# A change to a kernel

A Trainium2 kernel in raw Bass. Each change is traced through the code before it is run; then its result is given, and at the end why.

## The inputs

From the reference program:

~~~python
kernel_name = 'mk_decoder_postln_d4_seqx_r8_5c126a'
~~~

The reference program's inputs, by name, type and shape:

~~~text
x: float32 [8, 128, 128]
ctx_768: float32 [8, 77, 96]
mask_BxS_bf1: bool [8, 128]
mask_BxS2_bf1: bool [8, 77]
L0_attn_Wq: float32 [128, 128]
L0_attn_Wk: float32 [128, 128]
L0_attn_Wv: float32 [128, 128]
L0_xattn_Wq: float32 [128, 1024]
L0_xattn_Wk: float32 [96, 1024]
L0_xattn_Wv: float32 [96, 1024]
L0_xattn_Wo: float32 [1024, 128]
L0_xattn_bo: float32 [128]
L0_ffn_W1: float32 [128, 512]
L0_ffn_b1: float32 [512]
L0_ffn_A1: float32 [3, 128, 8]
L0_ffn_B1: float32 [3, 8, 512]
L0_ffn_R1: float32 [128, 3]
L0_ffn_W2: float32 [512, 128]
L0_ffn_b2: float32 [128]
L0_ffn_A2: float32 [3, 512, 8]
L0_ffn_B2: float32 [3, 8, 128]
L0_ffn_R2: float32 [512, 3]
L1_attn_qkv_w: float32 [384, 128]
L1_attn_qkv_b: float32 [384]
L1_attn_proj_w: float32 [128, 128]
L1_attn_proj_b: float32 [128]
L1_xattn_Wq: float32 [128, 1024]
L1_xattn_Wk: float32 [96, 1024]
L1_xattn_Wv: float32 [96, 1024]
L1_xattn_Wo: float32 [1024, 128]
L1_xattn_bo: float32 [128]
L1_ffn_clip_x: float32 [1]
L1_ffn_clip_down: float32 [1]
L1_ffn_w_gate: float32 [352, 128]
L1_ffn_w_up: float32 [352, 128]
L1_ffn_w_down: float32 [128, 352]
L2_attn_Wq: float32 [128, 128]
L2_attn_Wk: float32 [128, 128]
L2_attn_Wv: float32 [256, 128]
L2_attn_Wg: float32 [256, 128]
L2_attn_Wo: float32 [128, 256]
L2_attn_g_norm_w: float32 [64]
L2_xattn_Wq: float32 [128, 128]
L2_xattn_Wk: float32 [96, 128]
L2_xattn_Wv: float32 [96, 128]
L2_xattn_W_film_in: float32 [128, 256]
L2_xattn_b_film_in: float32 [256]
L2_xattn_W_film_out: float32 [128, 256]
L2_xattn_b_film_out: float32 [256]
L2_xattn_g_norm_in: float32 [128]
L2_xattn_b_norm_in: float32 [128]
L2_xattn_g_norm_out: float32 [128]
L2_xattn_b_norm_out: float32 [128]
L2_xattn_g_ffn: float32 [128]
L2_xattn_b_ffn: float32 [128]
L2_xattn_W1: float32 [128, 512]
L2_xattn_b1: float32 [512]
L2_xattn_W2: float32 [512, 128]
L2_xattn_b2: float32 [128]
L2_xattn_log_dt: float32 [128]
L2_xattn_A_re: float32 [128, 64]
L2_xattn_A_im: float32 [128, 64]
L2_xattn_C_re: float32 [128, 64]
L2_xattn_C_im: float32 [128, 64]
L2_xattn_D_skip: float32 [128]
L2_xattn_mod_gate: float32 []
L2_ffn_Wg: float32 [16, 128]
L2_ffn_We_gate: float32 [16, 64, 128]
L2_ffn_We_up: float32 [16, 64, 128]
L2_ffn_We_down: float32 [16, 128, 64]
L2_ffn_Ws_gate: float32 [256, 128]
L2_ffn_Ws_up: float32 [256, 128]
L2_ffn_Ws_down: float32 [128, 256]
L2_ffn_Wsg: float32 [1, 128]
L3_attn_wq: float32 [128, 128]
L3_attn_wk: float32 [128, 128]
L3_attn_wv: float32 [128, 128]
L3_attn_wo: float32 [128, 128]
L3_xattn_Wq: float32 [128, 512]
L3_xattn_Wk: float32 [96, 512]
L3_xattn_Wv: float32 [96, 512]
L3_xattn_Wo: float32 [512, 128]
L3_xattn_bo: float32 [128]
L3_ffn_W_r: float32 [128, 128]
L3_ffn_W_k: float32 [128, 128]
L3_ffn_W_v: float32 [128, 128]
L3_ffn_mu_r: float32 [128]
L3_ffn_mu_k: float32 [128]
~~~

## The kernel

This version passes the check below. Parts that the changes do not touch are left out, as marked.

~~~python
from contextlib import ExitStack
import concourse.bass as bass
from concourse import mybir
F32 = mybir.dt.float32
ALU = mybir.AluOpType
ACT = mybir.ActivationFunctionType
AX = mybir.AxisListType.X
B, S, D = 8, 128, 128
SK, DC = 77, 96
SLOTS = range(4)
HALVES = B // len(SLOTS)
GH = 8
# ... lines 13 to 33 left out
LATE = {
# ... lines 35 to 38 left out
    "l2x_maskf": (128, 616), "l2x_tmaskf": (128, 8),
    "l2f_wr": (128, 17), "l2f_gate": (128, 1280), "l2f_up": (128, 1280), "l2f_down": (128, 1280),
    "l2f_sel": (17, 1280),
    "l3a_w": (128, 512), "l3a_wv": (128, 128), "l3a_wo": (128, 128), "l3a_cos": (128, 128),
# ... lines 43 to 49 stand in the diff
COL = {n: i for i, n in enumerate([
    "l0x_bo", "l1x_bo", "l3x_bo", "l1a_bp", "clip_x", "clip_down", "g_in", "b_in", "g_ffn", "b_ffn",
    "g_out", "b_out", "b2", "gate", "mu_r", "mu_k", "log_dt", "d_skip"])}
LOAD_ORDER = [
    ["cols", "l0a_w", "ident", "center", "mean", "ones_row"],
    ["l0x_wq", "l0x_wk", "l0x_wv", "l0x_wo"],
    ["l0f_ar1", "l0f_w1", "l0f_b1", "l0f_ar2", "l0f_w2", "l0f_b2"],
# ... lines 57 to 63 stand in the diff
    ["l3x_wq", "l3x_wk", "l3x_wv", "l3x_wo"],
    ["l3f_w"],
]
LOAD_NAMES = ["l0a", "l0x", "l0f", "l1a", "l1x", "l1f", "l2a", "l2x", "l2f", "l3a", "l3x", "l3f"]
LOAD_LAST = ["l2f", "l3a", "l3x", "l3f"]
def st_norm(p):
    return f"pe:{p}cent act:{p}sq pe:{p}var act:{p}lnv act:{p}rstd dve:{p}x".split()
# ... lines 71 to 103 left out
def st_film():
    top = [f"dve:l2x.{n}{r}" for r in range(TOP_K // 8) for n in ("top", "cut")]
    return ["pe:l2x.qk", "pe:l2x.v", "act:l2x.qc", "dve:l2x.kc", "pe:l2x.scores", "dve:l2x.vc", "dve:l2x.scaled",
            "pool:l2x.work", *top, *"""dve:l2x.nmax act:l2x.exp dve:l2x.picked dve:l2x.sum
            dve:l2x.rsum dve:l2x.rmean dve:l2x.probs dve:l2x.mean pe:l2x.meanT act:l2x.meanTc pe:l2x.ct act:l2x.ctc
# ... lines 109 to 115 stand in the diff
    steps = """pe:l2f.route dve:l2f.nmax act:l2f.exp act:l2f.expw dve:l2f.w1 dve:l2f.w dve:l2f.top dve:l2f.two
        dve:l2f.cut dve:l2f.sel dve:l2f.sum dve:l2f.rsum dve:l2f.gates pe:l2f.gT act:l2f.gTc""".split()
    for g in range(5):
        steps += [f"pe:l2f.gu{g}", f"act:l2f.silu{g}", f"dve:l2f.u{g}", f"dve:l2f.hw{g}"]
# ... lines 120 to 129 left out
class Events:
# ... lines 131 to 139 left out
        self.last = {}
    def rank(self, name):
        return self.ranks[name]
    def value(self, eng, n, s):
        return (n + s // 4 * self.total[eng]) * (16 if eng == "sp" else 1)
    def after(self, name, s):
        eng, n = self.where[name]
        return self.sems[eng][s % 4], self.value(eng, n, s)
    def done(self, name, s):
        eng, n = self.where[name]
        assert self.last.get((eng, s), 0) == n - 1, f"{name} is out of order"
        self.last[eng, s] = n
        return self.sems[eng][s % 4], 16 if eng == "sp" else 1
# ... lines 153 to 168 left out
class Memory:
    def __init__(self, nc, ctx):
        def sb(name, shape):
            return ctx.enter_context(nc.sbuf_tensor(name, shape, F32))
# ... lines 173 to 180 left out
        self.toeplitz = self.early[:, :].rearrange("p (d t) -> p d t", d=D)
        self.x_all = sb("x_all", [128, B, S])
        self.ctx_all = sb("ctx_all", [DC, B, SK])
        self.carried = sb("carried", [128, B, 384])
        self.work = sb("work", [128, 4, 3176])
        self.y = HALVES * [sb(f"y{s}", [128, S]) for s in SLOTS]
        self.sq = HALVES * [sb(f"sq{s}", [128, S]) for s in SLOTS]
        self.rstd = HALVES * [sb(f"rstd{s}", [128, S]) for s in SLOTS]
        self.x = [self.x_all[:, b, :] for b in range(B)]
        self.ctx = [self.ctx_all[:, b, :] for b in range(B)]
# ... lines 191 to 203 stand in the diff
        mm, tr = nc.tensor.matmul, nc.tensor.transpose
        V = nc.vector
        G = nc.gpsimd
        ident = W["ident"]
        loaded = {n: ctx.enter_context(nc.semaphore(f"loaded_{n}")) for n in ["inputs", *LOAD_NAMES]}
        count = {n: 16 * len(g) for n, g in zip(LOAD_NAMES, LOAD_ORDER)}
        count["inputs"] = 16 * 2
# ... lines 211 to 217 stand in the diff
        nums = [q.num for v in sems.values() for q in v]
        cleared = range(min(nums), max(nums) + 1)
        assert len(cleared) == len(nums)
        def A(s):
            return M.ps[s][:, 0, :]
        def Bk(s):
            return M.ps[s][:, 1, :]
        def wk(s, a, n, rows=128):
            return M.work[0:rows, s % 4, a:a + n]
        def sm(s, a, n, rows=128):
            return M.small[s][0:rows, a:a + n]
        def bc(ap, shape):
            return ap.broadcast_to(shape)
# ... lines 231 to 240 left out
        def norm_pe(pe, E, s, p, y):
            yield E.rank(p + "cent")
            pe.wait_ge(*E.after(y, s))
            mm(A(s)[:, 0:128], W["center"], M.y[s][:, :], start=True, stop=True).then_inc(*E.done(p + "cent", s))
            yield E.rank(p + "var")
            pe.wait_ge(*E.after(p + "sq", s))
            mm(A(s)[:, 128:256], W["mean"], M.sq[s][:, :], start=True, stop=True).then_inc(*E.done(p + "var", s))
# ... lines 248 to 261 left out
        def l0a_pe(pe, E, s):
# ... lines 263 to 276 left out
            tr(Bk(s)[:, 128:256], wk(s, 384, 128), ident).then_inc(*E.done("l0a.probsT", s))
# ... lines 278 to 281 left out
        def l0a_act(act, E, s):
            yield E.rank("l0a.qkv")
            act.wait_ge(*E.after("l0a.proj", s))
            act_fn(wk(s, 0, 384), A(s)[:, 0:384], ACT.Copy).then_inc(*E.done("l0a.qkv", s))
# ... lines 286 to 291 left out
            act_fn(wk(s, 512, 128), Bk(s)[:, 128:256], ACT.Copy).then_inc(*E.done("l0a.probsTc", s))
        def l0a_dve(dve, E, s):
            yield E.rank("l0a.max")
            dve.wait_ge(*E.after("l0a.logits", s))
            V.tensor_reduce(sm(s, 0, 1), Bk(s)[:, 0:128], AX, ALU.max, negate=True).then_inc(*E.done("l0a.max", s))
# ... lines 297 to 306 left out
        def cross_pe(pe, E, s, p, heads, x):
# ... lines 308 to 356 left out
            pe.wait_ge(*E.after(f"{p}.{heads // GH - 1}.out", s))
# ... lines 358 to 362 left out
        def cross_act(act, E, s, p, heads):
            for g in range(heads // GH):
# ... lines 365 to 367 left out
                act_fn(wk(s, 0, 512), A(s), ACT.Copy).then_inc(*E.done(q + "qc", s))
                yield E.rank(q + "vc")
                act.wait_ge(*E.after(q + "v", s))
                act_fn(wk(s, 1024, 512, SK), A(s)[0:SK, :], ACT.Copy).then_inc(*E.done(q + "vc", s))
# ... lines 372 to 377 left out
                act_fn(wk(s, 0, 512, SK), A(s)[0:SK, :], ACT.Copy).then_inc(*E.done(q + "probsTa", s))
                yield E.rank(q + "out")
                act.wait_ge(*E.after(q + "av", s))
                act_fn(wk(s, 2152 + g * 512, 512), A(s), ACT.Copy).then_inc(*E.done(q + "out", s))
        def cross_dve(dve, E, s, p, heads):
            for g in range(heads // GH):
# ... lines 384 to 391 left out
                V.tensor_reduce(r3(sm(s, 0, GH), 2), scores, AX, ALU.max).then_inc(*E.done(q + "max", s))
# ... lines 393 to 399 left out
                V.tensor_reduce(sm(s, 8, GH), r3(probs, GH), AX, ALU.add).then_inc(*E.done(q + "sum", s))
# ... lines 401 to 418 left out
        def mole_pe(pe, E, s, x):
            if s == 0:
                pe.wait_ge(loaded["l0f"], count["l0f"])
            for k, chunks, at in (("1", 1, 0), ("2", 4, 128)):
# ... lines 423 to 426 left out
                for c in range(chunks):
                    src = M.x[s][:, :] if k == "1" else wk(s, 160 + c * 128, 128)
# ... lines 429 to 432 left out
                tr(Bk(s)[0:25, 256:384], wk(s, 0, 25), ident).then_inc(*E.done(q + "zT", s))
# ... lines 434 to 447 left out
        def mole_act(act, E, s):
            for k in "12":
# ... lines 450 to 457 left out
                act_fn(wk(s, 32, 128, 25), Bk(s)[0:25, 256:384], ACT.Copy).then_inc(*E.done(q + "zTc", s))
# ... lines 459 to 462 left out
        def mole_dve(dve, E, s, x):
            for k in "12":
# ... lines 465 to 469 left out
                V.tensor_reduce(sm(s, 0, 1), gz[:, 24:27], AX, ALU.max, negate=True).then_inc(*E.done(q + "max", s))
# ... lines 471 to 516 left out
        def flow_act(act, E, s):
# ... lines 518 to 532 left out
            act_fn(wk(s, 1152, 256), A(s)[:, 0:256], ACT.Copy).then_inc(*E.done("l1a.kvTc", s))
        def flow_dve(dve, E, s, x):
# ... lines 535 to 542 left out
            V.tensor_reduce(sm(s, 0, 2), r3(wk(s, 0, 256), 2), AX, ALU.add).then_inc(*E.done("l1a.sums", s))
# ... lines 544 to 559 left out
            V.tensor_reduce(sm(s, 4, 2), r3(wk(s, 640, 256), 2), AX, ALU.add).then_inc(*E.done("l1a.sums2", s))
# ... lines 561 to 577 left out
            V.tensor_reduce(sm(s, 8, 1), wk(s, 896, 128), AX, ALU.max, negate=True).then_inc(*E.done("l1a.srcmax", s))
# ... lines 579 to 586 left out
            V.tensor_scalar(sm(s, 10, 1), sm(s, 9, 1), 1.0 / S, None, ALU.mult).then_inc(*E.done("l1a.srcn", s))
# ... lines 588 to 617 left out
        def ffn_up_dve(dve, E, s):
# ... lines 619 to 631 left out
            V.tensor_tensor(M.carried[:, s, :], wk(s, 128, 384), Bk(s)[:, 0:384], ALU.mult).then_inc(*E.done("l1f.h", s))
# ... lines 633 to 658 left out
        def ret_pe(pe, E, s, x):
# ... lines 660 to 668 left out
            mm(Bk(s), M.x[s][:, :], W["l2a_vg"], start=True, stop=True).then_inc(*E.done("l2a.vg", s))
# ... lines 670 to 682 left out
            tr(A(s)[:, 128:256], wk(s, 2432, 128), ident).then_inc(*E.done("l2a.ogT", s))
# ... lines 684 to 688 left out
        def ret_act(act, E, s):
            yield E.rank("l2a.vgc")
            act.wait_ge(*E.after("l2a.vg", s))
            act_fn(wk(s, 768, 512), Bk(s), ACT.Copy).then_inc(*E.done("l2a.vgc", s))
# ... lines 693 to 706 left out
            act_fn(wk(s, 2560, 256), A(s)[:, 0:256], ACT.Copy).then_inc(*E.done("l2a.ogTc", s))
# ... lines 708 to 722 left out
        def ret_dve(dve, E, s, x):
# ... lines 724 to 728 left out
            V.tensor_tensor(wk(s, 1280, 512), A(s), W["l2a_decay"], ALU.mult).then_inc(*E.done("l2a.decayed", s))
            yield E.rank("l2a.ms")
            dve.wait_ge(*E.after("l2a.sq", s))
            V.tensor_reduce(sm(s, 0, 4), r3(wk(s, 1792, 256), 4), AX, ALU.add).then_inc(*E.done("l2a.ms", s))
# ... lines 733 to 744 left out
        def ret_pool(pool, E, s):
# ... lines 746 to 755 left out
            G.tensor_tensor(wk(s, 2048, 256), wk(s, 2048, 256), W["l2a_gn"], ALU.mult).then_inc(*E.done("l2a.gw", s))
        def film_pe(pe, E, s, x):
# ... lines 758 to 762 left out
            mm(A(s)[:, 128:128 + SK], W["l2x_wk"], M.ctx[s][:, :], start=True, stop=True).then_inc(*E.done("l2x.qk", s))
            yield E.rank("l2x.v")
            mm(Bk(s)[0:SK, 0:128], M.ctx[s][:, :], W["l2x_wv"], start=True, stop=True).then_inc(*E.done("l2x.v", s))
# ... lines 766 to 771 left out
            pe.wait_ge(*E.after("l2x.mean", s))
            tr(Bk(s)[0:SK, 128:256], wk(s, 1308, SK), ident).then_inc(*E.done("l2x.meanT", s))
# ... lines 774 to 785 left out
            yield E.rank("l2x.cent")
            mm(Bk(s)[:, 0:128], W["center"], M.x[s][:, :], start=True, stop=True).then_inc(*E.done("l2x.cent", s))
            yield E.rank("l2x.var")
            pe.wait_ge(*E.after("l2x.sq", s))
# ... lines 790 to 796 stand in the diff
            act_fn(wk(s, 0, 128), A(s)[:, 0:128], ACT.Copy).then_inc(*E.done("l2x.qc", s))
            yield E.rank("l2x.exp")
            act.wait_ge(*E.after("l2x.nmax", s))
            for h in range(4):
# ... lines 801 to 804 left out
            act_fn(wk(s, 1385, 128, SK), Bk(s)[0:SK, 128:256], ACT.Copy).then_inc(*E.done("l2x.meanTc", s))
            yield E.rank("l2x.ctc")
            act.wait_ge(*E.after("l2x.ct", s))
            act_fn(wk(s, 1513, 128), Bk(s)[:, 256:384], ACT.Copy).then_inc(*E.done("l2x.ctc", s))
# ... lines 809 to 823 left out
            act.wait_ge(*E.after("l2x.uT", s))
            act_fn(M.carried[:, s, 0:128], A(s)[:, 0:128], ACT.Copy)\
                .then_inc(*E.done("l2x.usave", s))
        def film_dve(dve, E, s):
# ... lines 828 to 839 left out
            V.scalar_tensor_tensor(r3(wk(s, 384, 4 * SK), 4), r3(A(s)[:, 0:4 * SK], 4), 32 ** -0.5,
                                   bc(mask, [128, 4, SK]), ALU.mult, ALU.add).then_inc(*E.done("l2x.scaled", s))
            for r in range(TOP_K // 8):
                yield E.rank(f"l2x.top{r}")
                dve.wait_ge(*E.after("l2x.work" if r == 0 else f"l2x.cut{r - 1}", s))
# ... lines 845 to 863 left out
            V.tensor_reduce(sm(s, 80, 4), r3(wk(s, 1000, 4 * SK), 4), AX, ALU.add).then_inc(*E.done("l2x.sum", s))
# ... lines 865 to 878 left out
            V.tensor_reduce(wk(s, 1308, SK), wk(s, 1000, 4 * SK).rearrange("p (h k) -> p k h", h=4), AX, ALU.add)\
                .then_inc(*E.done("l2x.mean", s))
# ... lines 881 to 885 left out
            V.tensor_scalar(wk(s, 2153, 128), wk(s, 2153, 128), M.col("g_in"), M.col("b_in"), ALU.mult, ALU.add)\
                .then_inc(*E.done("l2x.modm", s))
            yield E.rank("l2x.mod0")
            dve.wait_ge(*E.after("l2x.modm", s))
            dve.wait_ge(*E.after("l2x.filmc", s))
            V.scalar_tensor_tensor(wk(s, 2281, 128), wk(s, 1641, 128), 1.0, wk(s, 2153, 128), ALU.add, ALU.mult)\
# ... lines 892 to 905 stand in the diff
            for j in range(4):
                c = slice(j * 128, j * 128 + 128)
                mm(Bk(s)[:, c], W["l2x_w1"][:, c], wk(s, 640, 128), start=True, stop=False)
                last = mm(Bk(s)[:, c], W["l2x_b1"][:, c], W["ones_row"], start=False, stop=True)
            last.then_inc(*E.done("l2y.w1", s))
            yield E.rank("l2y.w2")
            pe.wait_ge(*E.after("l2y.gelu", s))
# ... lines 913 to 915 left out
            last.then_inc(*E.done("l2y.w2", s))
            yield from norm_pe(pe, E, s, "l2ym.", "l2y.t")
        def film_out_act(act, E, s):
            yield from norm_act(act, E, s, "l2yn.")
            yield E.rank("l2y.gelu")
            act.wait_ge(*E.after("l2y.w1", s))
            act_fn(wk(s, 768, 512), Bk(s), ACT.Gelu).then_inc(*E.done("l2y.gelu", s))
# ... lines 923 to 930 stand in the diff
            V.tensor_tensor(wk(s, 384, 128), wk(s, 384, 128), M.carried[:, s, 256:384], ALU.add)\
                .then_inc(*E.done("l2y.mod", s))
            yield E.rank("l2y.xt")
            dve.wait_ge(*E.after("l2y.mod", s))
            V.tensor_tensor(M.y[s][:, :], wk(s, 384, 128), M.x[s][:, :], ALU.add).then_inc(*E.done("l2y.xt", s))
            yield E.rank("l2yn.x")
            dve.wait_ge(*E.after("l2yn.rstd", s))
            V.tensor_tensor(wk(s, 512, 128), A(s)[:, 0:128], M.rstd[s][:, :], ALU.mult).then_inc(*E.done("l2yn.x", s))
            yield E.rank("l2y.h")
            dve.wait_ge(*E.after("l2yn.x", s))
            V.tensor_scalar(wk(s, 640, 128), wk(s, 512, 128), M.col("g_ffn"), M.col("b_ffn"), ALU.mult, ALU.add)\
                .then_inc(*E.done("l2y.h", s))
            yield E.rank("l2y.t")
            dve.wait_ge(*E.after("l2y.w2", s))
            V.scalar_tensor_tensor(M.y[s][:, :], A(s)[:, 0:128], M.col("b2"), M.y[s][:, :], ALU.add, ALU.add)\
                .then_inc(*E.done("l2y.t", s))
# ... lines 947 to 951 left out
            V.tensor_scalar(wk(s, 512, 128), wk(s, 512, 128), M.col("g_out"), M.col("b_out"), ALU.mult, ALU.add)\
                .then_inc(*E.done("l2y.xg", s))
            yield E.rank("l2y.y")
            dve.wait_ge(*E.after("l2y.xg", s))
            V.tensor_tensor(M.y[s][:, :], wk(s, 512, 128), M.x[s][:, :], ALU.add).then_inc(*E.done("l2y.y", s))
        def moe_pe(pe, E, s, x):
# ... lines 958 to 964 left out
            tr(Bk(s)[0:17, 0:128], sm(s, 44, 17), ident).then_inc(*E.done("l2f.gT", s))
# ... lines 966 to 981 left out
        def moe_act(act, E, s):
# ... lines 983 to 989 left out
            act_fn(wk(s, 0, 128, 17), Bk(s)[0:17, 0:128], ACT.Copy).then_inc(*E.done("l2f.gTc", s))
# ... lines 991 to 994 left out
        def moe_dve(dve, E, s, x):
# ... lines 996 to 1000 left out
            V.tensor_reduce(sm(s, 80, 1), A(s)[:, 0:16], AX, ALU.max, negate=True).then_inc(*E.done("l2f.nmax", s))
# ... lines 1002 to 1022 left out
            V.tensor_reduce(sm(s, 81, 1), sm(s, 44, 16), AX, ALU.add).then_inc(*E.done("l2f.sum", s))
# ... lines 1024 to 1041 left out
        def l3a_pe(pe, E, s, x):
# ... lines 1043 to 1057 left out
            tr(Bk(s)[:, 256:384], wk(s, 896, 128), ident).then_inc(*E.done("l3a.probsT", s))
# ... lines 1059 to 1064 left out
        def l3a_act(act, E, s):
            yield E.rank("l3a.v")
            act.wait_ge(*E.after("l3a.proj", s))
            act_fn(wk(s, 768, 128), Bk(s)[:, 0:128], ACT.Copy).then_inc(*E.done("l3a.v", s))
# ... lines 1069 to 1074 left out
            act_fn(wk(s, 1024, 128), Bk(s)[:, 256:384], ACT.Copy).then_inc(*E.done("l3a.probsTc", s))
            yield E.rank("l3a.out")
            act.wait_ge(*E.after("l3a.av", s))
            act_fn(wk(s, 1152, 128), Bk(s)[:, 384:512], ACT.Copy).then_inc(*E.done("l3a.out", s))
        def l3a_dve(dve, E, s, x):
# ... lines 1080 to 1084 left out
            V.tensor_reduce(sm(s, 0, 1), Bk(s)[:, 128:256], AX, ALU.max).then_inc(*E.done("l3a.max", s))
            yield E.rank("l3a.nmax")
            dve.wait_ge(*E.after("l3a.max", s))
            V.tensor_scalar(sm(s, 1, 1), sm(s, 0, 1), -D ** -0.5, None, ALU.mult).then_inc(*E.done("l3a.nmax", s))
# ... lines 1089 to 1145 left out
        def store_pe(pe, E, s, x):
            yield E.rank("out.T")
            pe.wait_ge(*E.after(x, s))
            tr(A(s)[:, 256:384], M.x[s][:, :], ident).then_inc(*E.done("out.T", s))
        def store_act(act, E, s):
            yield E.rank("out.c")
            act.wait_ge(*E.after("out.T", s))
            act_fn(M.sq[s][:, :], A(s)[:, 256:384], ACT.Copy).then_inc(*E.done("out.c", s))
        def store_sp(sp, E, s):
            yield E.rank("out.stored")
            sp.wait_ge(*E.after("out.c", s))
# ... lines 1157 to 1159 left out
            sp.wait_ge(*E.after("out.stored", s))
        low = sum(c for n, (_, c) in LATE.items() if n.startswith(("l2a", "l2x")))
        T = M.late[:, low:low + sum(LATE[n][1] for g in LOAD_LAST for n in LOAD_ORDER[LOAD_NAMES.index(g)])]
        zpow = T[:, 0:2048].rearrange("p (b c n) -> p b c n", b=16, c=2)
        upow = T[:, 2048:3072].rearrange("p (a c n) -> p a c n", a=8, c=2)
        prod = [T[:, 3072 + 2048 * k:5120 + 2048 * k].rearrange("p (b m) -> p b m", b=16) for k in range(2)]
        q_raw = T[:, 7168:8320]
        T = M.carried[:, :, :].rearrange("p a b -> p (a b)")
# ... lines 1168 to 1174 stand in the diff
            n, clock, pace = [0], [-5.0], [0.5]
            def link(ins):
                n[0] += 1
                ins.then_inc(prep_dve, 1)
                clock[0] += pace[0] if clock[0] >= 0 else 0.01
                stands.append(clock[0])
                yield clock[0]
                dve.wait_ge(prep_dve, n[0])
            yield clock[0]
            tt, ts = V.tensor_tensor, V.tensor_scalar
# ... lines 1185 to 1191 stand in the diff
            yield from link(ts(tmp[:, 2, :], tmp[:, 1, :], 1.0 / TWO_PI, ROUND, ALU.mult, ALU.add))
            yield from link(ts(tmp[:, 2, :], tmp[:, 2, :], ROUND, None, ALU.subtract))
            yield from link(V.scalar_tensor_tensor(tmp[:, 3, :], tmp[:, 2, :], -TWO_PI_HI, tmp[:, 1, :], ALU.mult, ALU.add))
            yield from link(V.scalar_tensor_tensor(tmp[:, 3, :], tmp[:, 2, :], TWO_PI_HI - TWO_PI, tmp[:, 3, :], ALU.mult, ALU.add))
# ... lines 1196 to 1206 left out
            def cmul(out, a, b, m):
# ... lines 1208 to 1212 left out
                yield from link(tt(parts[3], a[1], b[0], ALU.mult))
                tt(out[0], parts[0], parts[1], ALU.subtract)
                yield from link(tt(out[1], parts[2], parts[3], ALU.add))
            def one(v):
# ... lines 1217 to 1228 stand in the diff
            zm = tmp[:, 14:16, :]
            yield from link(ts(zm[:, 0, :], z[:, 0, :], 1.0, None, ALU.subtract))
            yield from link(V.tensor_copy(zm[:, 1, :], z[:, 1, :]))
            yield from cmul(one(tmp[:, 16:18, :]), one(ssm[:, 2:4, :]), one(zm), 1)
            conj = tmp[:, 18:20, :]
            V.tensor_copy(conj[:, 0, :], ssm[:, 0, :])
            ts(conj[:, 1, :], ssm[:, 1, :], -1.0, None, ALU.mult)
            yield from link(tt(tmp[:, 20:22, :], ssm[:, 0:2, :], ssm[:, 0:2, :], ALU.mult))
# ... lines 1237 to 1247 stand in the diff
            yield from link(ts(upow[:, :, 1, :], upow[:, :, 1, :], -1.0, None, ALU.mult))
            marks["upow"] = n[0]
# ... lines 1250 to 1258 stand in the diff
            c = COL["mu_r"]
            ts(M.omu[:, :], W["cols"][:, c:c + 2], -1.0, 1.0, ALU.mult, ALU.add)
            ts(W["l2x_maskf"], M.masks[:, 0:B * SK], 1.0, 1e30, ALU.subtract, ALU.mult)
            yield from link(V.tensor_copy(W["l2x_tmaskf"], M.masks[:, B * SK:]))
# ... lines 1263 to 1281 left out
        def prep_act_steps(act):
            yield -5
            act.wait_ge(loaded["l0a"], count["l0a"])
            act_fn(tmp[:, 39, 0:1], M.col("log_dt"), ACT.Exp).then_inc(prep_act, 1)
            yield -1
            act.wait_ge(prep_dve, marks["angles"])
            act_fn(tmp[:, 5, :], tmp[:, 0, :], ACT.Exp).then_inc(prep_act, 1)
            act_fn(tmp[:, 6, :], tmp[:, 3, :], ACT.Sin).then_inc(prep_act, 1)
            act_fn(tmp[:, 7, :], tmp[:, 4, :], ACT.Sin).then_inc(prep_act, 1)
        def prep_pool_steps(pool):
            for a in range(8):
                yield stands[marks["upow"] + a - 1] - 0.5 * (SUM_PACE if a else 0)
                pool.wait_ge(prep_dve, marks["upow"])
                if a >= 2:
                    pool.wait_ge(prep_dve, marks["upow"] + a - 1)
# ... lines 1297 to 1305 stand in the diff
            ["dve:xmax"])
        with nc.Block() as block:
            @block.vector
            def _(dve):
                def program(s):
                    yield from l0a_dve(dve, E, s)
                    yield from norm_dve(dve, E, s, "n0a.")
                    yield from cross_dve(dve, E, s, "l0x", 16)
                    yield from norm_dve(dve, E, s, "n0x.")
                    yield from mole_dve(dve, E, s, "n0x.x")
                    yield from norm_dve(dve, E, s, "n0f.")
                    yield from flow_dve(dve, E, s, "n0f.x")
                    yield from norm_dve(dve, E, s, "n1a.")
                    yield from cross_dve(dve, E, s, "l1x", 16)
                    yield from norm_dve(dve, E, s, "n1x.")
                    yield E.rank("xmax")
                    dve.wait_ge(*E.after("n1x.x", s))
                    V.tensor_reduce(M.maxima[:, s:s + 1], M.x[s][:, :], AX, ALU.max,
                                    apply_absolute_value=True).then_inc(*E.done("xmax", s))
                E.staggered(dve, program, prep_dve_steps(dve))
            @block.scalar
            def _(act):
                table["exp_ln"] = False
                def program(s):
                    yield from l0a_act(act, E, s)
                    yield from norm_act(act, E, s, "n0a.")
                    yield from cross_act(act, E, s, "l0x", 16)
                    yield from norm_act(act, E, s, "n0x.")
                    yield from mole_act(act, E, s)
                    yield from norm_act(act, E, s, "n0f.")
                    yield from flow_act(act, E, s)
                    yield from norm_act(act, E, s, "n1a.")
                    yield from cross_act(act, E, s, "l1x", 16)
                    yield from norm_act(act, E, s, "n1x.")
                E.staggered(act, program, prep_act_steps(act))
            @block.gpsimd
            def _(pool):
                def program(s):
                    yield from cross_pool(pool, E, s, "l0x", 16)
                    yield from cross_pool(pool, E, s, "l1x", 16)
                E.staggered(pool, program, prep_pool_steps(pool))
            @block.tensor
            def _(pe):
                def program(s):
                    yield from l0a_pe(pe, E, s)
                    yield from norm_pe(pe, E, s, "n0a.", "l0a.y")
                    yield from cross_pe(pe, E, s, "l0x", 16, "n0a.x")
                    yield from norm_pe(pe, E, s, "n0x.", "l0x.y")
                    yield from mole_pe(pe, E, s, "n0x.x")
                    yield from norm_pe(pe, E, s, "n0f.", "l0f.y")
                    yield from flow_pe(pe, E, s, "n0f.x")
                    yield from norm_pe(pe, E, s, "n1a.", "l1a.y")
                    yield from cross_pe(pe, E, s, "l1x", 16, "n1a.x")
                    yield from norm_pe(pe, E, s, "n1x.", "l1x.y")
                E.staggered(pe, program)
            @block.sync
            def _(sp):
                sp.dma_start(ssm, dram["ssm"]).then_inc(ssm_in, 16)
                sp.dma_start(M.x_all[:, :, :], dram["xT"]).then_inc(loaded["inputs"], 16)
                for n, names in zip(LOAD_NAMES, LOAD_ORDER):
                    for w in names if n not in LOAD_LAST else []:
                        sp.dma_start(W[w], dram[w]).then_inc(loaded[n], 16)
                    if n == "l0a":
                        sp.dma_start(M.ctx_all[:, :, :], dram["ctxT"]).then_inc(loaded["inputs"], 16)
                    if n == "l1x":
                        sp.dma_start(M.masks[:, :], dram["masks"]).then_inc(masks_in, 16)
        nc.all_engine_barrier(sems_to_clear=cleared)
        def quant_scale(at, clip, out_at):
            mx, cur = M.maxima, M.small[0]
            dve_step, act_step, pool_step, pe_step = chain
            with nc.Block() as block:
# ... lines 1377 to 1384 stand in the diff
                    if out_at == 16:
                        for v in range(9):
                            last = tr(M.ps[v // 3][:, 0, v % 3 * 128:v % 3 * 128 + 128],
                                      q_raw[:, v * 128:v * 128 + 128], ident)
                        last.then_inc(pe_step, 1)
                @block.scalar
                def _(act):
                    nc.scalar.activation(cur[:, 0:1], M.col(clip), ACT.Exp, scale=-1.0).then_inc(act_step, 1)
                    if out_at == 16:
                        act.wait_ge(pe_step, 1)
                        for k, name in enumerate(("l1f_gateT", "l1f_upT", "l1f_downT")):
                            nc.scalar.activation(W[name], M.ps[k][:, 0, 0:384], ACT.Copy).then_inc(act_step, 1)
                @block.gpsimd
                def _(pool):
                    pool.wait_ge(dve_step, 1)
                    G.partition_all_reduce(cur[:, 2:3], cur[:, 1:2], 128, bass.bass_isa.ReduceOp.max)\
                        .then_inc(pool_step, 1)
                @block.vector
                def _(dve):
                    V.tensor_reduce(cur[:, 1:2], mx[:, at:at + 8], AX, ALU.max).then_inc(dve_step, 1)
                    dve.wait_ge(act_step, 1)
                    V.tensor_scalar(cur[:, 3:4], cur[:, 0:1], 1.0, None, ALU.add).then_inc(dve_step, 1)
                    dve.wait_ge(dve_step, 2)
                    V.reciprocal(cur[:, 4:5], cur[:, 3:4]).then_inc(dve_step, 1)
                    dve.wait_ge(dve_step, 3)
                    dve.wait_ge(pool_step, 1)
                    V.tensor_scalar(mx[:, out_at:out_at + 1], cur[:, 2:3], cur[:, 4:5], 1.0 / QMAX, ALU.mult, ALU.mult)\
                        .then_inc(dve_step, 1)
                    dve.wait_ge(dve_step, 4)
                    V.reciprocal(mx[:, out_at + 1:out_at + 2], mx[:, out_at:out_at + 1]).then_inc(dve_step, 1)
            nc.all_engine_barrier(sems_to_clear=cleared)
        quant_scale(0, "clip_x", 16)
        E = Events(sems, SKEW["B"], st_ffn_up())
        with nc.Block() as block:
            @block.sync
            def _(sp):
                for n in LOAD_LAST:
                    for w in LOAD_ORDER[LOAD_NAMES.index(n)]:
                        sp.dma_start(W[w], dram[w]).then_inc(loaded[n], 16)
            @block.tensor
            def _(pe):
                def program(s):
                    yield from ffn_up_pe(pe, E, s)
                E.staggered(pe, program)
            @block.scalar
            def _(act):
                table["exp_ln"] = False
                def program(s):
                    yield from ffn_up_act(act, E, s)
                E.staggered(act, program)
            @block.vector
            def _(dve):
                def program(s):
                    yield from ffn_up_dve(dve, E, s)
                E.staggered(dve, program)
        nc.all_engine_barrier(sems_to_clear=cleared)
        quant_scale(8, "clip_down", 18)
        E = Events(sems, SKEW["C"], st_ffn_down(), st_norm("n1f."), st_ret(), st_norm("n2a."),
                   st_film())
        with nc.Block() as block:
            @block.tensor
            def _(pe):
                def program(s):
                    yield from ffn_down_pe(pe, E, s)
                    yield from norm_pe(pe, E, s, "n1f.", "l1f.y")
                    yield from ret_pe(pe, E, s, "n1f.x")
                    yield from norm_pe(pe, E, s, "n2a.", "l2a.y")
                    yield from film_pe(pe, E, s, "n2a.x")
                E.staggered(pe, program)
            @block.scalar
            def _(act):
                table["exp_ln"] = False
                def program(s):
                    yield from norm_act(act, E, s, "n1f.")
                    yield from ret_act(act, E, s)
                    yield from norm_act(act, E, s, "n2a.")
                    yield from film_act(act, E, s)
                E.staggered(act, program)
            @block.vector
            def _(dve):
                def program(s):
                    yield from ffn_down_dve(dve, E, s)
                    yield from norm_dve(dve, E, s, "n1f.")
                    yield from ret_dve(dve, E, s, "n1f.x")
                    yield from norm_dve(dve, E, s, "n2a.")
                    yield from film_dve(dve, E, s)
                E.staggered(dve, program)
            @block.gpsimd
            def _(pool):
                def program(s):
                    yield from ret_pool(pool, E, s)
                    yield from film_pool(pool, E, s)
# ... lines 1477 to 1497 stand in the diff
            st_norm("n3a."), st_cross("l3x", 8), st_norm("n3x."), st_mixffn(), st_norm("n3f."), st_store())
        with nc.Block() as block:
            @block.tensor
            def _(pe):
                def program(s):
                    yield from film_out_pe(pe, E, s)
                    yield from norm_pe(pe, E, s, "n2x.", "l2y.y")
                    yield from moe_pe(pe, E, s, "n2x.x")
                    yield from norm_pe(pe, E, s, "n2f.", "l2f.y")
                    yield from l3a_pe(pe, E, s, "n2f.x")
                    yield from norm_pe(pe, E, s, "n3a.", "l3a.y")
                    yield from cross_pe(pe, E, s, "l3x", 8, "n3a.x")
                    yield from norm_pe(pe, E, s, "n3x.", "l3x.y")
                    yield from mixffn_pe(pe, E, s)
                    yield from norm_pe(pe, E, s, "n3f.", "l3f.y")
                    yield from store_pe(pe, E, s, "n3f.x")
                E.staggered(pe, program)
            @block.scalar
            def _(act):
                table["exp_ln"] = False
                def program(s):
                    yield from film_out_act(act, E, s)
                    yield from norm_act(act, E, s, "n2x.")
                    yield from moe_act(act, E, s)
                    yield from norm_act(act, E, s, "n2f.")
                    yield from l3a_act(act, E, s)
                    yield from norm_act(act, E, s, "n3a.")
                    yield from cross_act(act, E, s, "l3x", 8)
                    yield from norm_act(act, E, s, "n3x.")
                    yield from mixffn_act(act, E, s)
                    yield from norm_act(act, E, s, "n3f.")
                    yield from store_act(act, E, s)
                E.staggered(act, program)
            @block.vector
            def _(dve):
                def program(s):
                    yield from film_out_dve(dve, E, s)
                    yield from norm_dve(dve, E, s, "n2x.")
                    yield from moe_dve(dve, E, s, "n2x.x")
                    yield from norm_dve(dve, E, s, "n2f.")
                    yield from l3a_dve(dve, E, s, "n2f.x")
                    yield from norm_dve(dve, E, s, "n3a.")
                    yield from cross_dve(dve, E, s, "l3x", 8)
                    yield from norm_dve(dve, E, s, "n3x.")
                    yield from mixffn_dve(dve, E, s, "n3x.x")
                    yield from norm_dve(dve, E, s, "n3f.")
                E.staggered(dve, program)
            @block.gpsimd
            def _(pool):
                def program(s):
                    yield from rotate_pool(pool, E, s, "l3a.")
                    yield from cross_pool(pool, E, s, "l3x", 8)
                E.staggered(pool, program)
            @block.sync
            def _(sp):
                def program(s):
                    yield from store_sp(sp, E, s)
                E.staggered(sp, program)
        nc.all_engine_barrier(sems_to_clear=cleared)
# ... lines 1557 to 1563 stand in the diff
    ang = (np.arange(S, dtype=f)[None, :] * np.tile(inv, 8)[:, None]).astype(f)
    sign = np.tile(np.repeat(np.array([-1, 1], f), 16), 4)[:, None]
    c["l2a_cos"], c["l2a_sin"] = np.cos(ang), np.sin(ang) * sign
    diff = np.arange(S)[None, :] - np.arange(S)[:, None]
# ... lines 1568 to 1581 left out
def lay_out(np, a):
# ... lines 1583 to 1585 left out
        return np.concatenate(ws, axis=1)
# ... lines 1587 to 1626 left out
    col = {"l0x_bo": "L0_xattn_bo", "l1x_bo": "L1_xattn_bo", "l3x_bo": "L3_xattn_bo", "l1a_bp": "L1_attn_proj_b",
# ... lines 1628 to 1635 left out
def kernel(**inputs):
# ... lines 1637 to 1639 left out
    nc = bacc.Bacc("TRN2", target_bir_lowering=False, num_devices=1)
    arrays = lay_out(np, {k: np.asarray(v) for k, v in inputs.items()})
    arrays.update(constants(np))
    arrays = {k: np.ascontiguousarray(v) for k, v in arrays.items()}
# ... lines 1644 to 1650 stand in the diff
~~~

## The check

Each version is built for the chip and then run in the instruction-level simulator with its race detector on. The run must end, and the outputs must be finite and agree with the reference within bounds. A version can fail by a data race, a semaphore race, a deadlock, NaN or inf, wrong values, a read of memory that it has not written, or a refusal by the build. The simulator fills memory that was never written with NaN and refuses most reads of bytes that still belong to an earlier tile. The race detector takes semaphore waits and drains, with what follows from them, as order. Queue order serves between TensorE's matmuls and transposes, except in the row-tile case below; on another engine it does not order a compute instruction's write after an earlier compute instruction's read, whatever the distance. It also counts as data races, when nothing orders them, two engines on one PSUM bank and 32-partition quadrant, reads included; two matmuls from different row tiles of one tiling mode into one bank and quadrant; and two Pool instructions in which different Q7 cores both read or both write the same 16 partitions, the cores being counted from each operand's start partition. A wait on an engine's compute instruction covers its earlier compute instructions. Most reads of SBUF or PSUM bytes last written under another tensor's name are refused, padding included.

## Change 1, to the kernel above

~~~diff
--- before.py
+++ after.py
@@ -43,7 +43,7 @@
     "l3a_sin": (128, 128),
     "l3x_wq": (128, 512), "l3x_wk": (96, 512), "l3x_wv": (96, 512), "l3x_wo": (128, 512),
     "l3f_w": (128, 384),
-    "ident": (128, 128), "anti": (128, 128), "center": (128, 128), "mean": (128, 128),
+    "ident": (128, 128), "center": (128, 128), "mean": (128, 128),
     "ones_row": (1, 128), "cols": (128, 24), "heads": (128, 4), "l1f_downT": (128, 384),
 }
 ON_CHIP = {"l1f_gateT", "l1f_upT", "l1f_downT", "l2x_maskf", "l2x_tmaskf"}
@@ -57,7 +57,7 @@
     ["l1a_w", "l1a_wp", "l1a_brow", "l1a_block"],
     ["l1x_wq", "l1x_wk", "l1x_wv", "l1x_wo"],
     ["l1f_gate", "l1f_up", "l1f_down"],
-    ["heads", "anti", "l2a_w", "l2a_vg", "l2a_wo", "l2a_cos", "l2a_sin", "l2a_decay", "l2a_gn"],
+    ["heads", "l2a_w", "l2a_vg", "l2a_wo", "l2a_cos", "l2a_sin", "l2a_decay", "l2a_gn"],
     ["l2x_wq", "l2x_wk", "l2x_wv", "l2x_film", "l2x_filmb", "l2x_w1", "l2x_b1", "l2x_w2"],
     ["l2f_wr", "l2f_gate", "l2f_up", "l2f_down", "l2f_sel"],
     ["l3a_w", "l3a_wv", "l3a_wo", "l3a_cos", "l3a_sin"],
@@ -109,7 +109,7 @@
             pe:l2x.film act:l2x.filmc pe:l2x.cent act:l2x.sq pe:l2x.var act:l2x.lnv act:l2x.rstd
             dve:l2x.x1 dve:l2x.modm dve:l2x.mod0 dve:l2x.mod pe:l2x.uT act:l2x.usave""".split()]
 def st_film_out():
-    return """pe:l2y.yT dve:l2y.modm dve:l2y.mod dve:l2y.xt""".split() + st_norm("l2yn.") \
+    return """dve:l2y.modm dve:l2y.mod dve:l2y.xt""".split() + st_norm("l2yn.") \
         + "dve:l2y.h pe:l2y.w1 act:l2y.gelu pe:l2y.w2 dve:l2y.t".split() + st_norm("l2ym.") \
         + ["dve:l2y.xg", "dve:l2y.y"]
 def st_moe():
@@ -191,13 +191,13 @@
         self.small = HALVES * [sb(f"small{s}", [128, 96]) for s in SLOTS]
         self.eps = sb("eps", [128, 4])
         self.maxima = sb("maxima", [128, 2 * B + 16])
-        self.krev = sb("krev", [128, 256])
+        self.taps = sb("taps", [128, 256])
         self.omu = sb("omu", [128, 2])
         self.masks = ctx.enter_context(nc.sbuf_tensor("masks", [128, B * SK + B], mybir.dt.uint8))
         self.ps = HALVES * [ctx.enter_context(nc.psum_tensor(f"ps{s}", [128, 2, 512], F32)) for s in SLOTS]
     def col(self, name):
         return self.w["cols"][:, COL[name]:COL[name] + 1]
-def build(nc, dram, out, krev_dram):
+def build(nc, dram, out, taps_dram, y_dram):
     with ExitStack() as ctx:
         M = Memory(nc, ctx)
         W = M.w
@@ -211,7 +211,9 @@
         ssm_in = ctx.enter_context(nc.semaphore("ssm_in"))
         masks_in = ctx.enter_context(nc.semaphore("masks_in"))
         prep_dve, prep_act, prep_pool = (ctx.enter_context(nc.semaphore(f"prep_{e}")) for e in ("dve", "act", "pool"))
-        krev_stored = ctx.enter_context(nc.semaphore("krev_stored"))
+        taps_stored = ctx.enter_context(nc.semaphore("taps_stored"))
+        y_stored = ctx.enter_context(nc.semaphore("y_stored"))
+        y_back = ctx.enter_context(nc.semaphore("y_back"))
         toeplitz_loaded = ctx.enter_context(nc.semaphore("toeplitz_loaded"))
         sems = {e: [ctx.enter_context(nc.semaphore(f"{e}_done{s}")) for s in SLOTS]
                 for e in ("pe", "act", "dve", "pool", "sp")}
@@ -790,7 +792,7 @@
             mm(Bk(s)[:, 128:256], W["mean"], M.sq[s][:, :], start=True, stop=True).then_inc(*E.done("l2x.var", s))
             yield E.rank("l2x.uT")
             pe.wait_ge(*E.after("l2x.mod", s))
-            tr(A(s)[:, 0:128], wk(s, 2281, 128), ident).then_inc(*E.done("l2x.uT", s))
+            tr(A(s)[:, 0:128], wk(s, 2409, 128), ident).then_inc(*E.done("l2x.uT", s))
         def film_act(act, E, s):
             yield E.rank("l2x.qc")
             act.wait_ge(*E.after("l2x.qk", s))
@@ -892,14 +894,13 @@
                 .then_inc(*E.done("l2x.mod0", s))
             yield E.rank("l2x.mod")
             dve.wait_ge(*E.after("l2x.mod0", s))
-            V.tensor_tensor(wk(s, 2281, 128), wk(s, 2281, 128), wk(s, 1769, 128), ALU.add).then_inc(*E.done("l2x.mod", s))
+            V.tensor_tensor(wk(s, 2409, 128)[:, ::-1], wk(s, 2281, 128), wk(s, 1769, 128), ALU.add)\
+                .then_inc(*E.done("l2x.mod", s))
         def film_pool(pool, E, s):
             yield E.rank("l2x.work")
             pool.wait_ge(*E.after("l2x.scaled", s))
             G.tensor_copy(wk(s, 692, 4 * SK), wk(s, 384, 4 * SK)).then_inc(*E.done("l2x.work", s))
         def film_out_pe(pe, E, s):
-            yield E.rank("l2y.yT")
-            mm(A(s)[:, 0:128], M.carried[:, s, 0:128], W["anti"], start=True, stop=True).then_inc(*E.done("l2y.yT", s))
             yield from norm_pe(pe, E, s, "l2yn.", "l2y.xt")
             yield E.rank("l2y.w1")
             pe.wait_ge(*E.after("l2y.h", s))
@@ -923,8 +924,8 @@
             yield from norm_act(act, E, s, "l2ym.")
         def film_out_dve(dve, E, s):
             yield E.rank("l2y.modm")
-            dve.wait_ge(*E.after("l2y.yT", s))
-            V.scalar_tensor_tensor(wk(s, 384, 128), M.carried[:, s, 128:256], 1.0, A(s)[:, 0:128], ALU.add, ALU.mult)\
+            V.scalar_tensor_tensor(wk(s, 384, 128), M.carried[:, s, 128:256], 1.0, M.carried[:, s, 0:128],
+                                   ALU.add, ALU.mult)\
                 .then_inc(*E.done("l2y.modm", s))
             yield E.rank("l2y.mod")
             dve.wait_ge(*E.after("l2y.modm", s))
@@ -1168,7 +1169,7 @@
         ssm = T[:, 0:256].rearrange("p (v n) -> p v n", v=4)
         tmp = T[:, 256:256 + 2560].rearrange("p (v n) -> p v n", n=64)
         chain = [sems[e][0] for e in ("dve", "act", "pool", "pe")]
-        START, SUM_PACE = 4, 8
+        START, SUM_PACE = 10, 8
         marks = {}
         stands = []
         def prep_dve_steps(dve):
@@ -1185,7 +1186,7 @@
             V.memset(M.eps[:, 0:1], LN_EPS)
             V.memset(M.eps[:, 2:3], -FLOW_EPS)
             V.memset(M.eps[:, 3:4], 0.0)
-            yield from link(V.memset(M.krev[:, 128:256], 0.0))
+            yield from link(V.memset(M.taps[:, 0:127], 0.0))
             dve.wait_ge(ssm_in, 16)
             dve.wait_ge(prep_act, 1)
             yield from link(ts(tmp[:, 0:2, :], ssm[:, 0:2, :], tmp[:, 39, 0:1], None, ALU.mult))
@@ -1217,12 +1218,12 @@
                 return v[:, 0:1, :], v[:, 1:2, :]
             def many(v, m):
                 return tuple(bc(q, [128, m, 64]) for q in one(v))
-            V.memset(zpow[:, 15, 0, :], 1.0)
-            yield from link(V.memset(zpow[:, 15, 1, :], 0.0))
+            V.memset(zpow[:, 0, 0, :], 1.0)
+            yield from link(V.memset(zpow[:, 0, 1, :], 0.0))
             base, spare = z, tmp[:, 10:12, :]
             for m in (1, 2, 4, 8):
-                old = zpow[:, 16 - m:16, :, :]
-                new = zpow[:, 16 - 2 * m:16 - m, :, :]
+                old = zpow[:, 0:m, :, :]
+                new = zpow[:, m:2 * m, :, :]
                 yield from cmul((new[:, :, 0, :], new[:, :, 1, :]), (old[:, :, 0, :], old[:, :, 1, :]), many(base, m), m)
                 yield from cmul(one(spare), one(base), one(base), 1)
                 base, spare = spare, (base if m > 1 else tmp[:, 12:14, :])
@@ -1237,11 +1238,11 @@
             yield from cmul(one(tmp[:, 22:24, :]), one(tmp[:, 16:18, :]), one(conj), 1)
             yield from link(tt(tmp[:, 24, :], tmp[:, 20, :], tmp[:, 21, :], ALU.add))
             yield from link(V.reciprocal(tmp[:, 24, :], tmp[:, 24, :]))
-            yield from link(V.scalar_tensor_tensor(upow[:, 7, :, :], tmp[:, 22:24, :], 2.0, bc(tmp[:, 24:25, :], [128, 2, 64]),
+            yield from link(V.scalar_tensor_tensor(upow[:, 0, :, :], tmp[:, 22:24, :], 2.0, bc(tmp[:, 24:25, :], [128, 2, 64]),
                                         ALU.mult, ALU.mult))
             for m in (1, 2, 4):
-                old = upow[:, 8 - m:8, :, :]
-                new = upow[:, 8 - 2 * m:8 - m, :, :]
+                old = upow[:, 0:m, :, :]
+                new = upow[:, m:2 * m, :, :]
                 yield from cmul((new[:, :, 0, :], new[:, :, 1, :]), (old[:, :, 0, :], old[:, :, 1, :]), many(base, m), m)
                 yield from cmul(one(spare), one(base), one(base), 1)
                 base, spare = spare, base
@@ -1250,9 +1251,9 @@
             pace[0] = SUM_PACE
             for a in range(8):
                 dve.wait_ge(prep_pool, a + 1)
-                yield from link(V.tensor_reduce(M.krev[:, 16 * a:16 * a + 16], prod[a % 2], AX, ALU.add))
-            yield from link(tt(M.krev[:, 127:128], M.krev[:, 127:128], M.col("d_skip"), ALU.add))
-            marks["krev"] = n[0]
+                yield from link(V.tensor_reduce(M.taps[:, 127 + 16 * a:143 + 16 * a], prod[a % 2], AX, ALU.add))
+            yield from link(tt(M.taps[:, 127:128], M.taps[:, 127:128], M.col("d_skip"), ALU.add))
+            marks["taps"] = n[0]
             pace[0] = 1
             yield clock[0] + 1
             dve.wait_ge(masks_in, 16)
@@ -1297,9 +1298,9 @@
                 u = upow[:, a, :, :].rearrange("p c n -> p (c n)").rearrange("p (a m) -> p a m", a=1)
                 G.tensor_tensor(prod[a % 2], zpow[:, :, :, :].rearrange("p b c n -> p b (c n)"),
                                 bc(u, [128, 16, 128]), ALU.mult).then_inc(prep_pool, 1)
-            yield stands[marks["krev"] - 1]
-            pool.wait_ge(prep_dve, marks["krev"])
-            pool.dma_start(krev_dram, M.krev[:, :]).then_inc(krev_stored, 16)
+            yield stands[marks["taps"] - 1]
+            pool.wait_ge(prep_dve, marks["taps"])
+            pool.dma_start(taps_dram, M.taps[:, :]).then_inc(taps_stored, 16)
         E = Events(sems, SKEW["A"],
             st_l0a(), st_norm("n0a."), st_cross("l0x", 16), st_norm("n0x."), st_mole(),
             st_norm("n0f."), st_flow(), st_norm("n1a."), st_cross("l1x", 16), st_norm("n1x."),
@@ -1377,8 +1378,8 @@
                 @block.sync
                 def _(sp):
                     if out_at == 18:
-                        sp.wait_ge(krev_stored, 16)
-                        src = bass.AP(krev_dram.tensor, 0, [[1, 128], [256, 128], [1, 128]])
+                        sp.wait_ge(taps_stored, 16)
+                        src = bass.AP(taps_dram.tensor, 0, [[1, 128], [256, 128], [1, 128]])
                         sp.dma_start(M.toeplitz, src).then_inc(toeplitz_loaded, 16)
                 @block.tensor
                 def _(pe):
@@ -1477,21 +1478,39 @@
                 E.staggered(pool, program)
         nc.all_engine_barrier(sems_to_clear=cleared)
         dve_step, act_step, pool_step, pe_step = chain
+        y_rows = M.work[:, :, :].rearrange("p a b -> p (a b)")[:, 0:32 * S]
         with nc.Block() as block:
             @block.tensor
             def _(pe):
                 pe.wait_ge(toeplitz_loaded, 16)
-                for bank in range(2):
-                    for d in range(64 * bank, 64 * bank + 64):
-                        last = mm(M.ps[0][:, bank, d % 64 * B:d % 64 * B + B], M.toeplitz[:, d, :],
-                                  M.carried[:, :, d], start=True, stop=True)
+                for bank in range(8):
+                    for j in range(4):
+                        for g in range(4):
+                            d = 32 * g + 4 * bank + j
+                            last = mm(M.ps[bank // 2][32 * g:32 * g + B, bank % 2, j * 128:j * 128 + 128],
+                                      M.carried[:, :, d], M.toeplitz[:, d, :], start=True, stop=True)
                     last.then_inc(pe_step, 1)
             @block.vector
             def _(dve):
-                for bank in range(2):
+                for bank in range(0, 8, 2):
                     dve.wait_ge(pe_step, bank + 1)
-                    V.tensor_copy(M.carried[:, :, 64 * bank:64 * bank + 64],
-                                  M.ps[0][:, bank, :].rearrange("p (d b) -> p b d", b=B)).then_inc(dve_step, 1)
+                    V.tensor_copy(y_rows[:, bank * 512:bank * 512 + 512], M.ps[bank // 2][:, 0, :]).then_inc(dve_step, 1)
+            @block.scalar
+            def _(act):
+                for bank in range(1, 8, 2):
+                    act.wait_ge(pe_step, bank + 1)
+                    nc.scalar.activation(y_rows[:, bank * 512:bank * 512 + 512], M.ps[bank // 2][:, 1, :], ACT.Copy)\
+                        .then_inc(act_step, 1)
+            @block.sync
+            def _(sp):
+                sp.wait_ge(dve_step, 4)
+                sp.wait_ge(act_step, 4)
+                for g in range(4):
+                    sp.dma_start(y_dram[:, 32 * g:32 * g + 32, :].rearrange("b d t -> b (d t)"),
+                                 y_rows[32 * g:32 * g + B, :]).then_inc(y_stored, 16)
+                sp.wait_ge(y_stored, 16 * 4)
+                sp.dma_start(M.carried[:, :, 0:S], y_dram.rearrange("b d t -> d b t")).then_inc(y_back, 16)
+                sp.wait_ge(y_back, 16)
         nc.all_engine_barrier(sems_to_clear=cleared)
         E = Events(sems, SKEW["E"],
             st_film_out(), st_norm("n2x."), st_moe(), st_norm("n2f."), st_l3a(),
@@ -1557,7 +1576,7 @@
 def constants(np):
     f = np.float32
     eye = np.eye(128, dtype=f)
-    c = {"ident": eye, "anti": eye[::-1], "center": eye - f(1 / 128), "mean": np.full((128, 128), 1 / 128, f),
+    c = {"ident": eye, "center": eye - f(1 / 128), "mean": np.full((128, 128), 1 / 128, f),
          "ones_row": np.ones((1, 128), f), "heads": np.kron(np.eye(4, dtype=f), np.ones((32, 1), f)),
          "l1a_block": np.kron(np.eye(16, dtype=f), np.ones((8, 8), f))}
     inv = (1.0 / 10000.0 ** (np.arange(0, 32, 2, dtype=f) / f(32))).astype(f)
@@ -1644,7 +1663,8 @@
     dram = {k: nc.dram_tensor("in_" + k, v.shape, mybir.dt.from_np(v.dtype), kind="ExternalInput").ap()
             for k, v in arrays.items()}
     out = nc.dram_tensor("out", (B, S, D), F32, kind="ExternalOutput").ap()
-    krev_dram = nc.dram_tensor("krev_by_row", (128, 256), F32, kind="Internal").ap()
-    build(nc, dram, out, krev_dram)
+    taps_dram = nc.dram_tensor("kernel_by_row", (128, 256), F32, kind="Internal").ap()
+    y_dram = nc.dram_tensor("conv_output", (B, D, S), F32, kind="Internal").ap()
+    build(nc, dram, out, taps_dram, y_dram)
     r = run(nc, [{"in_" + k: v for k, v in arrays.items()}], core_ids=[0])
     return r.results[0]["out"]
~~~

### Trace

1. The hunks, in order.
- `LATE`, `LOAD_ORDER`: `"anti"` leaves both; `count["l2a"]` is computed from `len(g)`.
- `st_film_out`: `pe:l2y.yT` removed.
- `Memory`: `krev` becomes `taps`, [128, 256]; `build` gains `y_dram`.
- Semaphores: `taps_stored`, new `y_stored`, `y_back`.
- `film_pe`: the transpose reads `wk(s, 2409, 128)`.
- `film_dve`: `l2x.mod` writes `wk(s, 2409, 128)[:, ::-1]`.
- `film_out_pe`: the `anti` matmul goes. `film_out_dve`: its wait goes, and `l2y.modm` reads `M.carried[:, s, 0:128]`.
- `START` 4 to 10.
- The memset covers `M.taps[:, 0:127]` in place of `krev[:, 128:256]`.
- `zpow`, `upow`: powers built upward from index 0.
- The reduces write `M.taps[:, 127 + 16 * a:143 + 16 * a]`; `d_skip` is added at column 127.
- Pool stores `M.taps[:, :]` to `taps_dram`; SP loads `M.toeplitz` from it with the same pattern.
- Convolution block: operands swapped, eight banks, copies on DVE and ACT into `y_rows` over `M.work`, a DRAM round trip into `M.carried`.
- `constants`, `kernel`: `anti` removed, `y_dram` (8, 128, 128) added.

2. The offset `low` sums names starting `l2a` or `l2x`; `anti` is not among them. The two new semaphores are allocated before `sems`, so `cleared` stays contiguous and `assert len(cleared) == len(nums)` holds.

3. Who writes `M.taps`? The writers are the memset, the eight reduces and the `d_skip` add.
- Memset: columns 0 to 126.
- a=0: `127:143`, columns 127 to 142. a=1: 143 to 158. a=4: 191 to 206. a=7: `239:255`, columns 239 to 254.
- The add rewrites column 127.

The union is columns 0 to 254. The old code covered 0 to 127 by reduces and 128 to 255 by memset, all 256. Is column 255 written elsewhere? Every printed use of the name `taps` is listed above, and the name is new, so unchanged lines cannot write it. Column 255 has no writer.

4. Who reads column 255? `pool.dma_start(taps_dram, M.taps[:, :]).then_inc(taps_stored, 16)` reads all 256 columns on all 128 partitions. It follows `pool.wait_ge(prep_dve, marks["taps"])`, so it is ordered after the writes, but 4 bytes per partition were never written under the name `taps`. This read happens in the first block on every schedule. It is a read of memory that the kernel has not written.

5. Does that column travel further? The pattern `[[1, 128], [256, 128], [1, 128]]` reads element p + 256d + t. The largest column is 127 + 127 = 254. Column 255 lands in `taps_dram` and is never loaded into `M.toeplitz`, so no NaN reaches arithmetic. The fault is confined to the store's read; the outputs would not show it.

6. Order inside the preparation. The memset is linked, so DVE waits on `prep_dve` after it. For m=1, `old` is `0:1` and `new` `1:2`; m=2 gives `0:2` and `2:4`; m=8 gives `0:8` and `8:16`. Every `old` is written before use. `upow` runs likewise to `4:8`. Tap a·16+b is `zpow[b]` times `upow[a]`, so column 127+k holds K[k], and K[0] takes `d_skip`. `START` is used in lines left out; the printed data waits do not depend on it.

7. The reversed write. `wk(s, 2409, 128)` spans 2409 to 2536, inside the 3176 columns and clear of its inputs 2281 to 2408 and 1769 to 1896. The Trainium skill's page "VectorE: DVE Perf Modes" names a step of ±1 among DVE access patterns, so a step of −1 along the free dimension is a hardware form. The PE transpose waits `E.after("l2x.mod", s)`. Could slot reuse at s+4 overwrite 2409 onward before the transpose of s? The retention stage writes 2304 and 2560 onward; the slot guard lives in `Events.staggered`, which is left out. Within one s, `l2x.mod` follows `l2a.y` through the chain of waits, so the retention readers are covered.

8. Values of the convolution. After the transpose, `carried[p, b, d]` = u_b[d, 127 − p]. `toeplitz[p, d, t]` = `taps[d, p + t]` = K[p + t − 127]. With j = 127 − p the sum is Σ u[j]·K[t − j], zero for t < j through the memset columns. The matmul gives out[b, t] for channel d, causal and unreversed.

9. PSUM placement. bank=0, j=0: g=0..3 give d = 0, 32, 64, 96 at partitions 0, 32, 64, 96 of `ps[0]` half 0, columns 0:128. bank=3, j=2, g=1: d = 46, `ps[1]` half 1, partitions 32 to 39, columns 256:384. bank=7, j=3, g=3: d = 127, `ps[3]` half 1. Each matmul has K = 128 rows from partition 0, so all share one row tile. The Trainium skill's page "TensorE: Matmul & The Clock Gate" allows outputs starting at partitions 0, 32, 64, 96 as column tiles and states that matmuls complete in program order, so one increment per bank suffices. Each has `start=True, stop=True`; by the page "PSUM — Partial Sum Buffer" the flag clears bits and leaves data, so neighbouring columns survive.

10. The copies. DVE waits `pe_step` ≥ 1, 3, 5, 7 for banks 0, 2, 4, 6; ACT waits 2, 4, 6, 8. PE never returns to a finished bank, and DVE and ACT read different banks. The copies read all 128 partitions, while this block writes 8 of each 32. The rest hold earlier data under the same `ps` names: full-bank writes are printed, as `mm(Bk(s), M.x[s][:, :], W["l2a_vg"]...)`, and `A(s)` is read whole at `qc` in passing code. Those rows are not stored.

11. The round trip. `y_rows` column (4·bank + j)·128 + t on partition 32g + b matches `y_dram[b, 32g + 4·bank + j, t]`. SP waits `dve_step` 4 and `act_step` 4, both cleared at the preceding barrier. Four stores raise `y_stored` to 64, and only the total is awaited. The load into `M.carried[:, :, 0:S]` overwrites what PE read; ACT's last copy waited `pe_step` ≥ 8, which covers every matmul. `y_back` is awaited before the barrier.

12. The removed wait on `l2y.yT`. `l2y.modm` now reads `carried` in layout [d, b, t], ordered by the barrier. The first PE use of `A(s)` is `l2yn.cent`, which waits on `l2y.xt`. For s ≥ 4 the write to `wk(s, 384, 128)` relies on the slot guard in the lines left out. Both SBUF inputs start at partition 0.

13. Weighing. The indices, semaphores and values of the new convolution close on printed lines. One fault is certain and comes in the first block: the Pool DMA reads column 255 of `M.taps`, which nothing writes. The build stage shows no forbidden operand. The remaining doubt is whether an unwritten column that is merely copied is refused; the check lists such a read as a failure. The forecast is a read of unwritten memory at the store to `taps_dram`.

Verdict before the run: it reads memory that it has not written, or goes out of bounds (chance of passing: 17 in 100).

### Result

The version read memory that it had not written, or went out of bounds.

~~~text
RuntimeError: Attempt to read data for sbuf tensor taps (id: 30) accessed memory that's partially uninitialized
~~~

## Trying a fix

Step 4 found this fault, on the column that step 3 showed to have no writer. The message names `taps`, and "partially uninitialized" fits column 255 in the store to `taps_dram`; id 30 is the tensor's own. The repair must write that column before the store.

~~~diff
--- before.py
+++ after.py
@@ -1187,5 +1187,5 @@
             V.memset(M.eps[:, 2:3], -FLOW_EPS)
             V.memset(M.eps[:, 3:4], 0.0)
-            yield from link(V.memset(M.taps[:, 0:127], 0.0))
+            yield from link(V.memset(M.taps[:, :], 0.0))
             dve.wait_ge(ssm_in, 16)
             dve.wait_ge(prep_act, 1)
~~~

The memset now writes all 256 columns, so the store reads only written bytes. It is linked: DVE waits on `prep_dve` before anything later, which orders the reduces and the `d_skip` add after it. Counts and space stay the same, and the taps keep their values. The remaining risk is a second fault in the later convolution block, which the first one hid: slot guards left out, the eight-bank copies or the round trip. The printed waits there look complete. Chance of passing: 85 in 100.

The patched version passed the check.

The run confirms that the unwritten column was the fault and that nothing later fails the check; the patched version was not run on a chip. The patch cures the fault: column 255 is now written. "The repair must write that column" is too strong, since leaving it out of the store would also do. Nothing of the change is given up; columns 127 to 254 are merely written once more.

## Why change 1 failed

The deciding rule comes from the check: a DMA's read of SBUF bytes that the kernel has not written fails, a plain copy included. In the kernel before the change, the reduces wrote `krev` columns 0 to 127 and the memset 128 to 255, so the same whole-buffer store was covered.

Only the checker objects: column 255 is never loaded from `taps_dram`, so on a chip the stale word would stay unused in DRAM (not run).

The trace in hindsight. The forecast was right. Steps 3 and 4 decided it, and they hold on a recount. The result settles the doubt of step 13: an unwritten column that is merely copied is refused. The trace named no second fault. The patched version keeps the reversed write, the PSUM placement, the whole-bank copies and the DRAM round trip unchanged, so the check accepts what steps 7 to 12 describe; that settles nothing about the chip. Steps 6 (`START`), 7 and 12 (the slot guard) rested on left-out lines. Step 10 showed a full-bank write for `Bk(s)` but inferred one for `A(s)` from a read.

To carry over. When a change shifts the offsets at which a buffer is filled piecewise, form the union of the written column ranges and compare it with the range that each later read covers, a DMA that copies the whole buffer with `[:, :]` included.
